# A change to a kernel

A Trainium2 kernel in raw Bass for eight cores. Each change is traced through the code before it is run; then its result is given, and at the end why.

## The inputs

From the reference program:

~~~python
kernel_name = 'mk_sandwich_d2_jaxref_1024_8b6366'
~~~

The reference program's inputs, by name, type and shape, before any split over the cores:

~~~text
L0_attn_x: float32 [8, 2048, 1024]
L0_attn_wq: float32 [1024, 1024]
L0_attn_bq: float32 [1024]
L0_attn_wk: float32 [1024, 1024]
L0_attn_bk: float32 [1024]
L0_attn_wv: float32 [1024, 1024]
L0_attn_bv: float32 [1024]
L0_attn_wo: float32 [1024, 1024]
L0_attn_bo: float32 [1024]
L0_ffn_Wqkv: float32 [6, 1024, 3072]
L0_ffn_q_scale: float32 [6, 64]
L0_ffn_k_scale: float32 [6, 64]
L0_ffn_Wo: float32 [6, 1024, 1024]
L0_ffn_ln_g: float32 [6, 1024]
L0_ffn_ln_b: float32 [6, 1024]
L0_ffn_W1: float32 [6, 1024, 5460]
L0_ffn_b1: float32 [6, 5460]
L0_ffn_W2: float32 [6, 2730, 1024]
L0_ffn_b2: float32 [6, 1024]
L1_attn_w_qkv: float32 [1024, 3072]
L1_attn_w_out: float32 [1024, 1024]
L1_attn_bandha_gate: float32 [16, 8]
L1_ffn_G1_R: float32 [1, 32, 4, 32]
L1_ffn_G2_R: float32 [4, 16, 1, 16]
L1_ffn_G1_I: float32 [1, 32, 4, 32]
L1_ffn_G2_I: float32 [4, 16, 1, 16]
L1_ffn_bias_real: float32 [512]
L1_ffn_bias_imag: float32 [512]
~~~

## The kernel

This version passes the check below. Parts that the changes do not touch are left out, as marked.

~~~python
import numpy as np
import concourse.bass as bass
import concourse.mybir as mybir
from concourse.bass_utils import run_bass_kernel_spmd
AF = mybir.ActivationFunctionType
OP = mybir.AluOpType
AX = mybir.AxisListType
F32 = mybir.dt.float32
BF16 = mybir.dt.bfloat16
N = 2048
D = 1024
NCH = 8
# ... lines 13 to 19 left out
class Tally:
# ... lines 21 to 24 left out
    def up(self, sem, key, by=1):
        self.count[sem] = self.count.get(sem, 0) + by
        self.new[key] = self.count[sem]
    def now(self, sem):
        return self.count.get(sem, 0)
    def at(self, *key):
        if self.table is None:
            return 1
        return self.table[key]
# ... lines 34 to 81 left out
def host_b3_inputs(inp):
# ... lines 83 to 86 left out
    def build_AB(G1, G2):
        A = np.zeros((4, 512, 512), f)
        B = np.zeros((4, 512, 512), f)
        for c in range(4):
            G1c = G1[0, :, c, :]
            G2c = G2[c, :, 0, :]
            for g in range(16):
                A[c, np.arange(32)[:, None] * 16 + g, np.arange(32)[None, :] * 16 + g] = G1c
            for b in range(32):
                B[c, b * 16 + np.arange(16)[:, None], b * 16 + np.arange(16)[None, :]] = G2c.T
        return np.ascontiguousarray(A), np.ascontiguousarray(B)
# ... lines 98 to 138 left out
    kk, mm = w.shape[-2:]
# ... lines 140 to 144 left out
def place(nc, table):
    k = Kern()
    k.nc = nc
    k.T = Tally(table)
# ... lines 149 to 155 left out
    def at(name, shape, dt, off):
        assert off + size(shape, dt) <= k.limit, name
        return nc.alloc_sbuf_tensor_at(name, shape, dt, offset=off)
# ... lines 159 to 208 left out
    k.lnhx = [xh(k, 0, 0, 1024), k.lnx[:, 0:1024]]
# ... lines 210 to 278 left out
    k.mm = nc.alloc_semaphore("mm")
# ... lines 280 to 313 left out
def xf(k, c, shifted, a, b):
    base = c * CW + 1 - (1 if shifted and c >= 4 else 0)
    return k.xT[:, base + a: base + b]
# ... lines 317 to 328 left out
def ln_act(k, e, tag, kind):
    T = k.T
    bf = kind in ("pre", "postx")
    for c in range(NCH):
        if c:
            e.wait_ge(k.mm, T.at(tag, "stat", c - 1, NIT - 1))
        if bf:
            src = xf(k, c, False, 0, N)
            T.up("act", (tag, "xs", c), 1)
            e.activation(k.lnx[:, :], src, AF.Copy).then_inc(k.act, 1)
        else:
            src = k.subout[:, c * N:(c + 1) * N]
        T.up("act", (tag, "sq", c))
        e.activation(k.lnq[:, :], src, AF.Square).then_inc(k.act, 1)
    immc = k.C["immc"]
    for it in range(NIT):
        e.wait_ge(k.mm, T.at(tag, "stat", NCH - 1, it))
# ... lines 346 to 355 left out
def ln_pe(k, e, tag, kind):
    T = k.T
    for c in range(NCH):
        e.wait_ge(k.act, T.at(tag, "sq", c))
        for it in range(NIT):
# ... lines 361 to 363 left out
            T.up("mm", (tag, "stat", c, it))
# ... lines 365 to 374 left out
def ln_dve(k, e, tag, kind, out_xT=False, gate=None):
    T = k.T
# ... lines 377 to 387 left out
    for i, (c, it) in enumerate(ln_order(kind)):
        tb = k.ln_tmp[i % 2]
        s0, s1 = it * 512, it * 512 + 512
        if kind == "post":
            src = k.subout[:, c * N + s0:c * N + s1]
        else:
            src = xf(k, c, False, s0, s1)
        if i == 0:
            e.wait_ge(k.mm, T.at(tag, "rM", NIT - 1))
        else:
            e.wait_ge(k.dve, T.now("dve"))
        T.up("dve", (tag, "scale", c, it))
        e.tensor_tensor(tb[:, :], src, half_bank(k, it), OP.mult).then_inc(k.dve, 1)
        e.wait_ge(k.dve, T.now("dve"))
        if kind == "pre":
# ... lines 403 to 405 left out
            if out_xT:
# ... lines 407 to 409 left out
                e.tensor_tensor(xf(k, c, False, s0, s1), tb[:, :], k.psm[it][:, :],
                                OP.subtract).then_inc(k.dve, 1)
        else:
# ... lines 413 to 415 left out
            e.wait_ge(k.dve, T.now("dve"))
            T.up("dve", (tag, "out", i))
            e.tensor_tensor(xf(k, c, False, s0, s1), tb[:, :], k.xo[i % 2][:, :], OP.add).then_inc(k.dve, 1)
def ln_sp(k, e, tag, kind, resid, scratch):
    T = k.T
    src = resid.rearrange("(c p) n -> p c n", p=128)
    for i, (c, it) in enumerate(ln_order(kind)):
# ... lines 423 to 427 left out
        e.dma_start(out=k.xo[i % 2][:, :], in_=src[:, c, it * 512:(it + 1) * 512]).then_inc(
            (k.xo0_in, k.xo1_in)[i % 2], 16)
def outproj_pool(k, e, tag, wo, strips_free, first, last):
    T = k.T
# ... lines 432 to 440 left out
    T = k.T
# ... lines 442 to 468 left out
def outproj_act(k, e, tag, bias):
    T = k.T
    for ec in range(8):
        if bias:
            e.wait_ge(k.dve, T.at(tag, "bo", ec))
        for it in range(NIT):
# ... lines 475 to 479 left out
            else:
                e.activation(dst, bank(k, obank(ec, it)), AF.Copy).then_inc(k.act, 1)
def outproj_dve_bias(k, e, tag):
    T = k.T
# ... lines 484 to 488 left out
    T = k.T
# ... lines 490 to 501 left out
def project_pe(k, e, tag, ln):
    T = k.T
    for n in range(64):
# ... lines 505 to 509 left out
        elif n > 7:
# ... lines 511 to 519 left out
    for n in range(32):
# ... lines 521 to 525 left out
        elif n < 8:
            e.wait_ge(k.act, T.at(tag, "ke", 56 + n))
        elif n % 2:
# ... lines 529 to 536 left out
def project_act(k, e, tag, biased):
    T = k.T
    for c in range(NCH):
        for it in range(NIT):
# ... lines 541 to 546 left out
            else:
                e.activation(dst, bank(k, n % 8), AF.Copy).then_inc(k.act, 1)
    for n in range(0, 32, 2):
# ... lines 550 to 552 left out
        e.activation(k.va[:, sc * 1024 + nh * 512:sc * 1024 + (nh + 1) * 512], bank(k, n % 8),
                     AF.Copy).then_inc(k.act, 1)
def project_dve(k, e, tag, biased):
    T = k.T
# ... lines 557 to 585 left out
    T = k.T
# ... lines 587 to 596 left out
    T = k.T
    _, h, hf = slots[i]
# ... lines 599 to 610 left out
    T = k.T
    _, h, n = slots[i]
    p, jc, hf = i % 2, n // 2, n % 2
# ... lines 614 to 622 left out
    T = k.T
# ... lines 624 to 640 left out
    T = k.T
# ... lines 642 to 656 left out
def b0_act(k, e):
    T = k.T
# ... lines 659 to 684 left out
    e.wait_ge(k.act, T.now("act"))
    ln_act(k, e, "b0ln2", "post")
def b0_rsum_act(k, e, h, it):
    T = k.T
# ... lines 689 to 692 left out
    elif h:
# ... lines 694 to 702 left out
    T = k.T
# ... lines 704 to 713 left out
    T = k.T
# ... lines 715 to 723 left out
    T = k.T
# ... lines 725 to 734 left out
    T = k.T
# ... lines 736 to 743 left out
    T = k.T
# ... lines 745 to 758 left out
    T = k.T
# ... lines 760 to 770 left out
def b0_dve(k, e):
    T = k.T
# ... lines 773 to 787 left out
    e.wait_ge(k.dve, T.now("dve"))
# ... lines 789 to 797 left out
    for h in range(H):
        for g in range(4):
# ... lines 800 to 806 left out
            elif g == 1 and h + 1 < H:
                b0_aug_copy_dve(k, e, h + 1)
            elif g == 3 and h + 1 < H:
# ... lines 810 to 816 left out
    e.wait_ge(k.dve, T.now("dve"))
    ln_dve(k, e, "b0ln2", "post")
def b0_pool(k, e):
    T = k.T
# ... lines 821 to 834 left out
    T = k.T
# ... lines 836 to 845 left out
    T = k.T
# ... lines 847 to 850 left out
def pieces(u, hf, t):
    if u == "A":
        out = [(-2, 0, 128, 0), (0, 0, 384, 128)]
    elif u == "B":
# ... lines 855 to 862 left out
def b1_tables_sp(k, e, l):
    T = k.T
# ... lines 865 to 868 left out
    for hf in range(2):
        if hf:
            e.wait_ge(k.dve, T.at("b1", "qk", l, 0, 7, 3))
        elif l:
# ... lines 873 to 877 left out
    T = k.T
# ... lines 879 to 887 left out
def wv_pool(k, e, l, hf, nh):
    T = k.T
    if hf:
        e.wait_ge(k.mm, T.at("b1", "wo", l, 0, 15))
    elif l:
        e.wait_ge(k.act, T.at("lnh", "gain", l - 1, 1, 15))
# ... lines 894 to 898 left out
def sq_pool(k, e, l, hf, c, g):
    T = k.T
# ... lines 901 to 905 left out
    elif g < 2:
# ... lines 907 to 912 left out
def b1_attn_pool(k, e, l):
    T = k.T
    for hf in range(2):
# ... lines 916 to 920 left out
        for c in range(NCH):
# ... lines 922 to 925 left out
            elif hf == 0:
# ... lines 927 to 937 left out
def proj_pe(k, e, l, hf, c, g):
    T = k.T
# ... lines 940 to 943 left out
    elif hf:
        e.wait_ge(k.dve, T.at("b1", "wor", l, 0, 15))
    elif l:
# ... lines 947 to 956 left out
def n2_pe(k, e, l, hf, c, g):
    T = k.T
    e.wait_ge(k.pool, T.at("b1", "sq", l, hf, c, g))
    if g == 0:
        if c:
            e.wait_ge(k.dve, T.at("b1", "t2", l, hf, c - 1, 3))
        elif hf:
            e.wait_ge(k.dve, T.at("b1", "wor", l, 0, 14))
        elif l:
            e.wait_ge(k.dve, T.at("b1", "w2r", l - 1, 1, 7, 0))
    T.up("mm", ("b1", "n2", l, hf, c, g))
    e.matmul(bank(k, 6)[32 * g:32 * g + 32, :], k.C["nsel"][:, :], k.sq[g % 2][:, :],
             start=True, stop=True).then_inc(k.mm, 1)
def rep_pe(k, e, l, hf, c, g):
    T = k.T
    e.wait_ge(k.act, T.at("b1", "rf", l, hf, c))
    if g:
        e.wait_ge(k.dve, T.at("b1", "t2", l, hf, c, g - 1))
    T.up("mm", ("b1", "rep", l, hf, c, g))
    e.matmul(bank(k, 6), k.C["nrep"][32 * g:32 * g + 32, :], k.rf[32 * g:32 * g + 32, :],
             start=True, stop=True).then_inc(k.mm, 1)
def swap_pe(k, e, l, hf, c, g):
    T = k.T
    e.wait_ge(k.dve, T.at("b1", "t0", l, hf, c, g))
    T.up("mm", ("b1", "swap", l, hf, c, g))
    e.matmul(bank(k, 6), k.C["swap"][:, :], k.t0[g % 2][:, :], start=True, stop=True).then_inc(k.mm, 1)
def vbanks(hf):
    return 4 if hf else 6
def v_pe(k, e, l, hf, n):
    T = k.T
    nh, sc = n // 8, n % 8
    if sc == 0:
        e.wait_ge((k.wv0_in, k.wv1_in)[nh], T.at("b1", "wv", l, hf if nh else 0, nh))
    nb = vbanks(hf)
    if n >= nb:
        e.wait_ge(k.act, T.at("b1", "v", l, hf, n - nb))
    elif hf:
        e.wait_ge(k.dve, T.at("b1", "wor", l, 0, 8 + n))
    elif l:
        e.wait_ge(k.dve, T.at("b1", "w2r", l - 1, 1, 4 + n // 2, n % 2))
    a = hf * 1024 + sc * 128
    for kc in range(NCH):
        i = e.matmul(bank(k, n % nb), xh(k, kc, a, a + 128, True), k.wv[nh][:, kc * 512:(kc + 1) * 512],
                     start=(kc == 0), stop=(kc == NCH - 1))
    T.up("mm", ("b1", "vmm", l, hf, n))
    i.then_inc(k.mm, 1)
def scores_pe(k, e, l, hf, c, t, u):
    T = k.T
    n = unit(c, t, u)
    if n == 0:
        e.wait_ge(k.act, T.at("b1", "v", l, hf, 15))
    elif n > 1:
        e.wait_ge(k.act, T.at("b1", "exp", l, hf, n - 2))
    if u == "A":
        e.wait_ge(k.dve, T.at("b1", "qk", l, hf, c, 2 * t + 1))
    for j, q0, w, o in pieces(u, hf, t):
        for par in range(2):
            r = slice(par * 64, par * 64 + 64)
            kk = 4 * t + j
            key = k.ktail[r, c * 256 + 256 + kk * 128:c * 256 + 384 + kk * 128] if kk < 0 else \
                k.kq[c % 2][r, kk * 128:(kk + 1) * 128]
            q = c * 1024 + t * 512 + q0
            i = e.matmul(bank(k, 2 * (n % 2) + par)[:, o:o + w], key, k.qo[r, q:q + w], start=True, stop=True)
    T.up("mm", ("b1", "st", l, hf, n))
    i.then_inc(k.mm, 1)
def pv_pe(k, e, l, hf, c, t, u):
    T = k.T
    n = unit(c, t, u)
    e.wait_ge(k.dve, T.at("b1", "mask", l, hf, n))
    if u == "A" and c + t == 0 and hf:
        e.wait_ge(k.dve, T.at("lnh", "mr", l, 0, 1))
    if u == "A" and c + t:
        e.wait_ge(k.dve, T.at("b1", "fo", l, hf, c - (t == 0), 1 - t))
    ps = pieces(u, hf, t)
    for i, (j, q0, w, o) in enumerate(ps):
        slot = (hf * 8 + 4 * t + j) % 10
        for out, ones in ((4, False), (5, True)):
            for par in range(2):
                h = 2 * c + par
                lhs = k.C["ones64"][:, :] if ones else k.vt[:, slot * 1024 + h * 64:slot * 1024 + (h + 1) * 64]
                i_ = e.matmul(bank(k, out)[par * 64:par * 64 + 64, q0:q0 + w], lhs,
                              k.E3[n % 3][:, par * 512 + o:par * 512 + o + w],
                              start=(u == "A" and i == 0), stop=(u == "C" and i == len(ps) - 1),
# ... lines 1040 to 1059 stand in the diff
        b = bank(k, 4 + 2 * hf + i)
        e.matmul(b, k.C["statA"][:, :], k.lnhx[hf][:, i * 512:i * 512 + 512], start=(c == 0), stop=False)
        m = e.matmul(b, k.C["statB"][:, :], k.lnhq[hf][:, i * 512:i * 512 + 512], start=False, stop=(c == 7))
    T.up("mm", ("lnh", "stat", l, hf, c))
    m.then_inc(k.mm, 1)
def lnh_chain_act(k, e, l, hf):
    T = k.T
    immc = k.C["immc"]
    e.wait_ge(k.mm, T.at("lnh", "stat", l, hf, 7))
    for i in range(2):
        T.up("act", ("lnh", "msq", l, hf, i))
        e.activation(k.f12[hf][i][0:64, :], bank(k, 4 + 2 * hf + i)[0:64, :], AF.Square,
                     scale=immc[0:64, 2:3]).then_inc(k.act, 1)
    for i in range(2):
        e.wait_ge(k.dve, T.at("lnh", "var", l, hf, i))
        T.up("act", ("lnh", "lnv", l, hf, i))
        e.activation(k.f12[hf][i][0:64, :], k.f12[hf][i][64:128, :], AF.Ln, bias=immc[0:64, 0:1]).then_inc(k.act, 1)
        e.wait_ge(k.act, T.at("lnh", "lnv", l, hf, i))
        T.up("act", ("lnh", "rstd", l, hf, i))
        e.activation(k.f12[hf][i][64:128, :], k.f12[hf][i][0:64, :], AF.Exp, scale=immc[0:64, 1:2]).then_inc(k.act, 1)
def lnh_chain_dve(k, e, l, hf):
    T = k.T
    for i in range(2):
        f, b = k.f12[hf][i], bank(k, 4 + 2 * hf + i)
        e.wait_ge(k.act, T.at("lnh", "msq", l, hf, i))
        T.up("dve", ("lnh", "var", l, hf, i))
        e.scalar_tensor_tensor(f[64:128, :], b[64:128, :], 1.0 / D, f[0:64, :], OP.mult, OP.subtract).then_inc(k.dve, 1)
    for i in range(2):
        f, b = k.f12[hf][i], bank(k, 4 + 2 * hf + i)
        e.wait_ge(k.act, T.at("lnh", "rstd", l, hf, i))
        T.up("dve", ("lnh", "mr", l, hf, i))
        e.scalar_tensor_tensor(f[0:64, :], b[0:64, :], 1.0 / D, f[64:128, :], OP.mult, OP.mult).then_inc(k.dve, 1)
def lnh_banks(k, hf, i):
    b = 6 if hf or i else 4
    return bank(k, b), bank(k, b + 1)
def lnh_rep_pe(k, e, l, hf, i):
    T = k.T
    f = k.f12[hf][i]
    rr, mm = lnh_banks(k, hf, i)
    e.wait_ge(k.dve, T.at("lnh", "mr", l, hf, 1))
    if hf == 0 and i:
        e.wait_ge(k.dve, T.at("b1", "t2", l, 1, 7, 3))
        e.wait_ge(k.act, T.at("b1", "raw", l, 1, 7, 3))
    elif hf == 0:
        e.wait_ge(k.dve, T.at("b1", "fo", l, 1, 7, 1))
    elif i:
        e.wait_ge(k.dve, T.at("lnh", "sub", l, 1, 0, 7))
    e.matmul(rr, k.C["rep64f"][64:128, :], f[64:128, :], start=True, stop=True)
    T.up("mm", ("lnh", "rep", l, hf, i))
    e.matmul(mm, k.C["rep64f"][0:64, :], f[0:64, :], start=True, stop=True).then_inc(k.mm, 1)
def lnh_apply_dve(k, e, l, hf, i, c):
    T = k.T
    n = c + 8 * (i if hf else 1 - i)
    tb = k.gb[hf][n % 4]
    rr, mm = lnh_banks(k, hf, i)
    a = hf * 1024 + i * 512
    if n > 3:
        e.wait_ge(k.act, T.at("lnh", "gain", l, hf, n - 4))
    if c == 0:
        e.wait_ge(k.mm, T.at("lnh", "rep", l, hf, i))
    T.up("dve", ("lnh", "mul", l, hf, i, c))
    e.tensor_tensor(tb[:, :], xf(k, c, True, a, a + 512), rr, OP.mult).then_inc(k.dve, 1)
    e.wait_ge(k.dve, T.at("lnh", "mul", l, hf, i, c))
    T.up("dve", ("lnh", "sub", l, hf, i, c))
    e.tensor_tensor(tb[:, :], tb[:, :], mm, OP.subtract).then_inc(k.dve, 1)
def lnh_gain_act(k, e, l, hf, i, c):
    T = k.T
    n = c + 8 * (i if hf else 1 - i)
    a = hf * 1024 + i * 512
    w = l * NCH + c
    e.wait_ge(k.dve, T.at("lnh", "sub", l, hf, i, c))
    T.up("act", ("lnh", "gain", l, hf, n))
    e.activation(xh(k, c, a, a + 512), k.gb[hf][n % 4][:, :], AF.Identity,
                 bias=k.st["lnb"][:, w:w + 1], scale=k.st["lng"][:, w:w + 1]).then_inc(k.act, 1)
def b1_attn_pe(k, e, l):
    T = k.T
    for hf in range(2):
        for g in range(4):
            proj_pe(k, e, l, hf, 0, g)
            v_pe(k, e, l, hf, g)
        v_pe(k, e, l, hf, 4)
        v_pe(k, e, l, hf, 5)
        if l == 0 and hf == 0:
            e.wait_ge(k.const_in, T.at("const"))
        for g in range(4):
            n2_pe(k, e, l, hf, 0, g)
        v_pe(k, e, l, hf, 6)
        v_pe(k, e, l, hf, 7)
        if hf:
            lnh_stat_pe(k, e, l, 0, 0)
            lnh_stat_pe(k, e, l, 0, 1)
        for g in range(4):
            rep_pe(k, e, l, hf, 0, g)
            v_pe(k, e, l, hf, 8 + 2 * g)
            swap_pe(k, e, l, hf, 0, g)
            proj_pe(k, e, l, hf, 1, g)
            v_pe(k, e, l, hf, 9 + 2 * g)
            if hf:
                lnh_stat_pe(k, e, l, 0, 2 + g)
        if hf:
            lnh_stat_pe(k, e, l, 0, 6)
            lnh_stat_pe(k, e, l, 0, 7)
        for c in range(NCH):
# ... lines 1163 to 1173 stand in the diff
            scores_pe(k, e, l, hf, c, 0, "C")
            if rot:
                rep_pe(k, e, l, hf, c + 1, 0)
            pv_pe(k, e, l, hf, c, 0, "B")
            scores_pe(k, e, l, hf, c, 1, "A")
            if pro:
                proj_pe(k, e, l, hf, c + 2, 1)
            if rot:
                swap_pe(k, e, l, hf, c + 1, 0)
            pv_pe(k, e, l, hf, c, 0, "C")
            if rot:
                rep_pe(k, e, l, hf, c + 1, 1)
            scores_pe(k, e, l, hf, c, 1, "B")
            if pro:
                proj_pe(k, e, l, hf, c + 2, 2)
            if rot:
                swap_pe(k, e, l, hf, c + 1, 1)
            pv_pe(k, e, l, hf, c, 1, "A")
            scores_pe(k, e, l, hf, c, 1, "C")
            if rot:
                rep_pe(k, e, l, hf, c + 1, 2)
            if pro:
                proj_pe(k, e, l, hf, c + 2, 3)
            if rot:
                swap_pe(k, e, l, hf, c + 1, 2)
            pv_pe(k, e, l, hf, c, 1, "B")
            if rot:
                rep_pe(k, e, l, hf, c + 1, 3)
            pv_pe(k, e, l, hf, c, 1, "C")
            if rot:
                swap_pe(k, e, l, hf, c + 1, 3)
        if hf:
            lnh_rep_pe(k, e, l, 0, 0)
        nb = 4 if hf else 8
        for j in range(16):
            ec, t = j // 2, j % 2
            if t == 0:
                e.wait_ge((k.wo0_in, k.wo1_in, k.wo2_in, k.wo3_in)[ec % 4], T.at("b1", "woin", l, hf, ec))
            if j >= nb:
                e.wait_ge(k.dve, T.at("b1", "wor", l, hf, j - nb))
            for dc in range(NCH):
                if j < 2 and dc == 7:
                    e.wait_ge(k.dve, T.at("b1", "fo", l, hf, 7, t))
                i = e.matmul(bank(k, j % nb), k.wo4[ec % 4][:, dc * 128:(dc + 1) * 128],
                             k.qo[:, dc * 1024 + t * 512:dc * 1024 + (t + 1) * 512],
                             start=(dc == 0), stop=(dc == NCH - 1))
            T.up("mm", ("b1", "wo", l, hf, j))
            i.then_inc(k.mm, 1)
def raw_act(k, e, l, hf, c, g):
    T = k.T
    e.wait_ge(k.mm, T.at("b1", "proj", l, hf, c, g))
    if c > 1:
        e.wait_ge(k.dve, T.at("b1", "t0", l, hf, c - 2, g))
        e.wait_ge(k.pool, T.at("b1", "sq", l, hf, c - 2, g))
    elif hf or l:
        pl, ph = (l, 0) if hf else (l - 1, 1)
        e.wait_ge(k.dve, T.at("b1", "t0", pl, ph, 6 + c, g))
    T.up("act", ("b1", "raw", l, hf, c, g))
    e.activation(k.raw[c % 2 * 4 + g][:, :], bank(k, 7), AF.Copy).then_inc(k.act, 1)
def v_act(k, e, l, hf, n):
    T = k.T
    nh, sc = n // 8, n % 8
    slot = (hf * 8 + sc) % 10
    e.wait_ge(k.mm, T.at("b1", "vmm", l, hf, n))
    T.up("act", ("b1", "v", l, hf, n))
    e.activation(k.vt[:, slot * 1024 + nh * 512:slot * 1024 + (nh + 1) * 512], bank(k, n % vbanks(hf)),
                 AF.Copy).then_inc(k.act, 1)
def rf_act(k, e, l, hf, c):
    T = k.T
    e.wait_ge(k.dve, T.at("b1", "n2m", l, hf, c))
    T.up("act", ("b1", "lnn", l, hf, c))
    e.activation(k.n2m[:, :], k.n2m[:, :], AF.Ln).then_inc(k.act, 1)
    e.wait_ge(k.act, T.at("b1", "lnn", l, hf, c))
    if c:
        e.wait_ge(k.mm, T.at("b1", "rep", l, hf, c - 1, 3))
    T.up("act", ("b1", "rf", l, hf, c))
    e.activation(k.rf[:, :], k.n2m[:, :], AF.Exp, scale=k.C["immc"][:, 1:2]).then_inc(k.act, 1)
def exp_act(k, e, l, hf, c, t, u):
    T = k.T
    n = unit(c, t, u)
    o = used(u, hf, t)
    e.wait_ge(k.mm, T.at("b1", "st", l, hf, n))
    if n > 2:
        e.wait_ge(k.mm, T.at("b1", "pv", l, hf, n - 3))
    T.up("act", ("b1", "exp", l, hf, n))
    e.activation(k.E3[n % 3][:, :].rearrange("p (a q) -> p a q", a=2)[:, :, o:512],
                 k.pbig[n % 2][:, :].rearrange("p (a q) -> p a q", a=2)[:, :, o:512], AF.Exp).then_inc(k.act, 1)
def rsum_act(k, e, l, hf, c, t):
    T = k.T
    e.wait_ge(k.mm, T.at("b1", "pv", l, hf, unit(c, t, "C")))
    if c + t:
        e.wait_ge(k.dve, T.at("b1", "fo", l, hf, c - (t == 0), 1 - t))
    T.up("act", ("b1", "lns", l, hf, c, t))
    e.activation(k.rs[:, :], bank(k, 5), AF.Ln).then_inc(k.act, 1)
    e.wait_ge(k.act, T.at("b1", "lns", l, hf, c, t))
    T.up("act", ("b1", "rs", l, hf, c, t))
    e.activation(k.rs[:, :], k.rs[:, :], AF.Exp, scale=k.C["immc"][:, 6:7]).then_inc(k.act, 1)
def b1_attn_act(k, e, l):
    for hf in range(2):
        for g in range(4):
            raw_act(k, e, l, hf, 0, g)
            v_act(k, e, l, hf, g)
        v_act(k, e, l, hf, 4)
        v_act(k, e, l, hf, 5)
        rf_act(k, e, l, hf, 0)
# ... lines 1279 to 1295 stand in the diff
            if rot:
                rf_act(k, e, l, hf, c + 1)
            exp_act(k, e, l, hf, c, 0, "A")
            exp_act(k, e, l, hf, c, 0, "B")
            if pro:
                raw_act(k, e, l, hf, c + 2, 0)
            exp_act(k, e, l, hf, c, 0, "C")
            exp_act(k, e, l, hf, c, 1, "A")
            if pro:
                raw_act(k, e, l, hf, c + 2, 1)
            rsum_act(k, e, l, hf, c, 0)
            exp_act(k, e, l, hf, c, 1, "B")
            if pro:
                raw_act(k, e, l, hf, c + 2, 2)
# ... lines 1310 to 1321 stand in the diff
def n2m_dve(k, e, l, hf, c):
    T = k.T
    e.wait_ge(k.mm, T.at("b1", "n2", l, hf, c, 3))
    if c:
        e.wait_ge(k.act, T.at("b1", "rf", l, hf, c - 1))
    T.up("dve", ("b1", "n2m", l, hf, c))
    e.tensor_scalar_max(k.n2m[:, :], bank(k, 6), 1e-24).then_inc(k.dve, 1)
def mask_dve(k, e, l, hf, c, t, u):
    T = k.T
    n = unit(c, t, u)
    o = used(u, hf, t)
    a, b = (max(o, 128), 384) if u == "C" else (o, 512)
    E = k.E3[n % 3][:, :].rearrange("p (a q) -> p a q", a=2)[:, :, a:b]
    m = k.P1["m" + u][:, a:b].unsqueeze(1).to_broadcast([128, 2, b - a])
    e.wait_ge(k.act, T.at("b1", "exp", l, hf, n))
    T.up("dve", ("b1", "mask", l, hf, n))
    e.tensor_tensor(E, E, m, OP.mult).then_inc(k.dve, 1)
def t0_dve(k, e, l, hf, c, g):
    T = k.T
    scol = k.st["qsc" if g % 2 == 0 else "ksc"][:, l:l + 1]
    e.wait_ge(k.mm, T.at("b1", "rep", l, hf, c, g))
    T.up("dve", ("b1", "t0", l, hf, c, g))
    e.scalar_tensor_tensor(k.t0[g % 2][:, :], k.raw[c % 2 * 4 + g][:, :], scol, bank(k, 6),
                           OP.mult, OP.mult).then_inc(k.dve, 1)
def t1_dve(k, e, l, hf, c, g):
    T = k.T
    A = k.rt["rtAq" if g % 2 == 0 else "rtAk"][:, g // 2 * 512:(g // 2 + 1) * 512]
    if c == 0 and g == 0:
        e.wait_ge(k.tab_in, T.at("b1", "tab", l, hf))
    e.wait_ge(k.dve, T.at("b1", "t0", l, hf, c, g))
    T.up("dve", ("b1", "t1", l, hf, c, g))
    e.tensor_tensor(k.t1[:, :], k.t0[g % 2][:, :], A, OP.mult).then_inc(k.dve, 1)
def rot_dve(k, e, l, hf, c, g):
    T = k.T
    t = g // 2
    B = k.rt["rtBq" if g % 2 == 0 else "rtBk"][:, t * 512:(t + 1) * 512]
    e.wait_ge(k.mm, T.at("b1", "swap", l, hf, c, g))
    T.up("dve", ("b1", "t2", l, hf, c, g))
    e.tensor_tensor(k.t2[:, :], bank(k, 6), B, OP.mult).then_inc(k.dve, 1)
    if g % 2 == 0:
        out = k.qo[:, c * 1024 + t * 512:c * 1024 + (t + 1) * 512]
        if c == 0 and t == 0 and (hf or l):
            pl, ph = (l, 0) if hf else (l - 1, 1)
            e.wait_ge(k.mm, T.at("b1", "wo", pl, ph, 15))
    else:
        out = k.kq[c % 2][:, t * 512:(t + 1) * 512]
    e.wait_ge(k.dve, T.at("b1", "t2", l, hf, c, g))
    if g == 3 and hf == 0:
        e.tensor_tensor(k.ktail[:, c * 256:(c + 1) * 256], k.t1[:, 256:512], k.t2[:, 256:512],
                        OP.add).then_inc(k.dve, 1)
        T.up("dve", ("b1", "kt", l, hf, c, g))
    T.up("dve", ("b1", "qk", l, hf, c, g))
    e.tensor_tensor(out, k.t1[:, :], k.t2[:, :], OP.add).then_inc(k.dve, 1)
def fo_dve(k, e, l, hf, c, t):
    T = k.T
    e.wait_ge(k.act, T.at("b1", "rs", l, hf, c, t))
    T.up("dve", ("b1", "fo", l, hf, c, t))
    e.tensor_tensor(k.qo[:, c * 1024 + t * 512:c * 1024 + (t + 1) * 512], bank(k, 4), k.rs[:, :],
                    OP.mult).then_inc(k.dve, 1)
def b1_attn_dve(k, e, l):
# ... lines 1382 to 1392 stand in the diff
            if rot:
                n2m_dve(k, e, l, hf, c + 1)
            mask_dve(k, e, l, hf, c, 0, "A")
            mask_dve(k, e, l, hf, c, 0, "B")
            if rot:
                t0_dve(k, e, l, hf, c + 1, 0)
                t1_dve(k, e, l, hf, c + 1, 0)
            mask_dve(k, e, l, hf, c, 0, "C")
# ... lines 1401 to 1406 stand in the diff
            fo_dve(k, e, l, hf, c, 0)
# ... lines 1408 to 1413 stand in the diff
            mask_dve(k, e, l, hf, c, 1, "C")
            if rot:
                rot_dve(k, e, l, hf, c + 1, 2)
                t0_dve(k, e, l, hf, c + 1, 3)
# ... lines 1418 to 1433 stand in the diff
            T.up("dve", ("b1", "wor", l, hf, j))
            e.tensor_tensor(x, x, bank(k, j % nb), OP.add).then_inc(k.dve, 1)
def b1_ffn_pool(k, e, l):
    T = k.T
    for hf in range(2):
        for mc in range(NMC):
            n = hf * NMC + mc
            if n > 2:
                e.wait_ge(k.mm, T.at("b1", "ag", l, (n - 3) // NMC, (n - 3) % NMC, 1))
            elif mc == 0:
                e.wait_ge(k.dve, T.at("b1", "qk", l, 1, 7, 3))
            elif mc == 2:
                e.wait_ge(k.mm, T.at("b1", "pv", l, 1, 47))
            T.up(f"w1s{n % 3}_in", ("b1", "w1", l, hf, mc), 16)
            e.dma_start(out=k.w1s[n % 3][:, :].rearrange("p (g kc m) -> p g kc m", g=2, m=128),
                        in_=k.W1p[l, mc]).then_inc((k.w1s0_in, k.w1s1_in, k.w1s2_in)[n % 3], 16)
            if mc == 5 or mc == 6:
                ec = mc - 5
                if hf:
                    e.wait_ge(k.mm, T.at("b1", "w2", l, 0, 6 + ec, 1))
                else:
                    e.wait_ge(k.act, T.at("lnh", "gain", l, 0, 15))
                T.up(f"w2s{ec}_in", ("b1", "w2in", l, hf, ec), 16)
                e.dma_start(out=k.w2s[ec][:, :].rearrange("p (kc m) -> p kc m", m=128),
                            in_=k.W2p[l, ec]).then_inc((k.w2s0_in, k.w2s1_in)[ec], 16)
        if hf and l + 1 < DEPTH:
            wv_pool(k, e, l + 1, 0, 0)
            wv_pool(k, e, l + 1, 0, 1)
            wqk_pool(k, e, l + 1, 0, 0)
            wqk_pool(k, e, l + 1, 0, 1)
        for ec in range(2, 8):
            e.wait_ge(k.mm, T.at("b1", "w2", l, hf, ec - 2, 1))
            T.up(f"w2s{ec % 2}_in", ("b1", "w2in", l, hf, ec), 16)
            e.dma_start(out=k.w2s[ec % 2][:, :].rearrange("p (kc m) -> p kc m", m=128),
                        in_=k.W2p[l, ec]).then_inc((k.w2s0_in, k.w2s1_in)[ec % 2], 16)
def b1_ffn_pe(k, e, l):
    T = k.T
    for hf in range(2):
        t0 = hf * 1024
        for n in range(2 * NMC):
            mc, it = n // 2, n % 2
            b = (hf * NMC + mc) % 3
            if it == 0:
                e.wait_ge((k.w1s0_in, k.w1s1_in, k.w1s2_in)[b], T.at("b1", "w1", l, hf, mc))
            np = 4 if hf else 3
            if n >= np:
                e.wait_ge(k.dve, T.at("b1", "m", l, hf, n - np))
            elif hf and n < 2:
                e.wait_ge(k.dve, T.at("b1", "w2r", l, 0, 6 + n, 1))
                e.wait_ge(k.act, T.at("lnh", "gain", l, 1, 15))
            elif n == 0:
                e.wait_ge(k.act, T.at("lnh", "gain", l, 0, 15))
                e.wait_ge(k.dve, T.at("b1", "wor", l, 1, 15))
            for g in range(2):
                for kc in range(NCH):
                    o = g * 1024 + kc * 128
                    i = e.matmul(bank(k, 2 * (n % np) + g), k.w1s[b][:, o:o + 128],
                                 xh(k, kc, t0 + it * 512, t0 + it * 512 + 512),
                                 start=(kc == 0), stop=(kc == NCH - 1))
            T.up("mm", ("b1", "ag", l, hf, mc, it))
            i.then_inc(k.mm, 1)
            if hf == 0 and n % 2 and 3 <= n < 19:
                lnh_stat_pe(k, e, l, 1, n // 2 - 1)
        for ec in range(8):
            e.wait_ge((k.w2s0_in, k.w2s1_in)[ec % 2], T.at("b1", "w2in", l, hf, ec))
            for it in range(2):
                j = ec * 2 + it
                nb = 8 if hf else 6
                if j >= nb:
                    e.wait_ge(k.dve, T.at("b1", "w2r", l, hf, (j - nb) // 2, it))
                elif hf:
                    e.wait_ge(k.dve, T.at("b1", "m", l, hf, 40 + j // 2))
                else:
                    e.wait_ge(k.dve, T.at("b1", "m", l, hf, (42, 43, 41)[j // 2]))
                if hf == 0 and j % 8 == 0:
                    lnh_rep_pe(k, e, l, 1, j // 8)
                for kc in range(NMC):
                    if ec == 0 and kc == NMC - 1:
                        e.wait_ge(k.dve, T.at("b1", "m", l, hf, 42 + it))
                    i = e.matmul(bank(k, j % nb), k.w2s[ec % 2][:, kc * 128:(kc + 1) * 128],
                                 k.Mst[:, kc * 1024 + it * 512:kc * 1024 + (it + 1) * 512],
                                 start=(kc == 0), stop=(kc == NMC - 1))
                T.up("mm", ("b1", "w2", l, hf, ec, it))
                i.then_inc(k.mm, 1)
def b1_ffn_act(k, e, l):
    T = k.T
    for hf in range(2):
        for n in range(2 * NMC):
            mc, it = n // 2, n % 2
            e.wait_ge(k.mm, T.at("b1", "ag", l, hf, mc, it))
            if n > 3:
                e.wait_ge(k.dve, T.at("b1", "m", l, hf, n - 4))
            elif hf:
                e.wait_ge(k.dve, T.at("b1", "m", l, 0, 40 + n))
            T.up("act", ("b1", "gel", l, hf, n))
# ... lines 1529 to 1535 stand in the diff
                c = n // 4
                e.wait_ge(k.dve, T.at("b1", "w2r", l, 0, c, 1))
                T.up("act", ("b1", "xb", l, 0, c))
                e.activation(xh(k, c, 0, 1024), xf(k, c, False, 0, 1024), AF.Copy).then_inc(k.act, 1)
        for n in range(0 if hf else 16):
            lnh_gain_act(k, e, l, 1, n // 8, n % 8)
    if l + 1 < DEPTH:
        for c in range(NCH):
            e.wait_ge(k.dve, T.at("b1", "w2r", l, 1, c, 1))
            T.up("act", ("b1", "xb", l, 1, c))
            e.activation(xh(k, c, 1024, N), xf(k, c, False, 1024, N), AF.Copy).then_inc(k.act, 1)
def b1_ffn_dve(k, e, l):
    T = k.T
    for hf in range(2):
        t0 = hf * 1024
        for n in range(2 * NMC):
            mc, it = n // 2, n % 2
            e.wait_ge(k.act, T.at("b1", "gel", l, hf, n))
            if n == 0 and hf:
                e.wait_ge(k.mm, T.at("b1", "w2", l, 0, 7, 1))
            T.up("dve", ("b1", "m", l, hf, n))
            e.scalar_tensor_tensor(k.Mst[:, mc * 1024 + it * 512:mc * 1024 + (it + 1) * 512],
# ... lines 1558 to 1564 stand in the diff
                if hf == 0:
                    lnh_apply_dve(k, e, l, 1, ec // 4, (2 * ec + it) % 8)
                e.wait_ge(k.mm, T.at("b1", "w2", l, hf, ec, it))
                x = xf(k, ec, False, t0 + it * 512, t0 + it * 512 + 512)
                T.up("dve", ("b1", "w2r", l, hf, ec, it))
                e.scalar_tensor_tensor(x, bank(k, (ec * 2 + it) % (8 if hf else 6)),
                                       k.st["b2s"][:, l * NCH + ec:l * NCH + ec + 1], x,
                                       OP.add, OP.add).then_inc(k.dve, 1)
def b1_pe(k, e):
    ln_pe(k, e, "b1ln1", "pre")
    for l in range(DEPTH):
        b1_attn_pe(k, e, l)
        b1_ffn_pe(k, e, l)
    ln_pe(k, e, "b1ln2", "postx")
def b1_act(k, e):
    T = k.T
    e.wait_ge(k.dve, T.at("b1", "x0z"))
    ln_act(k, e, "b1ln1", "pre")
    for l in range(DEPTH):
        b1_attn_act(k, e, l)
        b1_ffn_act(k, e, l)
    e.wait_ge(k.dve, T.at("b1", "w2r", 5, 1, 7, 1))
    ln_act(k, e, "b1ln2", "postx")
def b1_dve(k, e):
    T = k.T
    e.wait_ge(k.dve, T.now("dve"))
    e.memset(k.xT[:, :].rearrange("p (c w) -> p c w", w=CW)[:, :, 0:1], 0.0).then_inc(k.dve, 1)
    T.up("dve", ("b1", "x0z"))
    ln_dve(k, e, "b1ln1", "pre", out_xT=True, gate=("spill", 0))
    e.wait_ge(k.dve, T.now("dve"))
    for l in range(DEPTH):
        b1_attn_dve(k, e, l)
        b1_ffn_dve(k, e, l)
        e.wait_ge(k.dve, T.now("dve"))
    ln_dve(k, e, "b1ln2", "postx")
def b1_pool(k, e):
    for l in range(DEPTH):
        b1_attn_pool(k, e, l)
        b1_ffn_pool(k, e, l)
def b2_units():
    return [(c, it, j) for c in range(NCH) for it in range(NIT) for j in range(4 * it + 4)]
def b2_from(it, j):
    return max(0, 128 * (j - 4 * it))
def b2_pool(k, e):
    T = k.T
    for c in range(NCH):
        if c > 1:
            e.wait_ge(k.act, T.at("b2", "gate", c - 2))
        else:
            e.wait_ge(k.mm, T.at("b1", "w2", 5, 1, 7, 1))
        T.up(f"gl{c % 2}_in", ("b2", "glog", c), 16)
        e.dma_start(out=k.glog[c % 2][:, :], in_=k.glogd[c]).then_inc((k.gl0_in, k.gl1_in)[c % 2], 16)
    project_pool(k, e, "b2", k.w2qk, k.w2v, "b2ln1")
    outproj_pool(k, e, "b2", k.wout2, (k.mm, T.at("b2", "qk", 63)), 0, 8)
def b2_scores_pe(k, e, n):
    T = k.T
    c, it, j = b2_units()[n]
    o = b2_from(it, j)
    if n < 2:
        e.wait_ge(k.act, T.at("b2", "ve", 30))
        e.wait_ge(k.dve, T.at("b2", "ve", 31))
    else:
        e.wait_ge(k.act, T.at("b2", "exp", n - 2))
    for par in range(2):
        r = slice(par * 64, par * 64 + 64)
        i = e.matmul(k.pbig[n % 2][:, par * 512 + o:par * 512 + 512],
                     k.subout[r, c * N + j * 128:c * N + (j + 1) * 128],
                     k.OT[r, c * N + it * 512 + o:c * N + (it + 1) * 512], start=True, stop=True)
    T.up("mm", ("b2", "st", n))
    i.then_inc(k.mm, 1)
def b2_pv_pe(k, e, n):
    T = k.T
    c, it, j = b2_units()[n]
    o = b2_from(it, j)
    p = it % 2
    if j >= 4 * it:
        e.wait_ge(k.dve, T.at("b2", "mask", n))
    else:
        e.wait_ge(k.act, T.at("b2", "exp", n))
    if j == 0 and 4 * c + it > 1:
# ... lines 1645 to 1655 left out
    T = k.T
# ... lines 1657 to 1667 left out
    T = k.T
# ... lines 1669 to 1672 left out
def b2_act(k, e):
    T = k.T
# ... lines 1675 to 1688 left out
    e.wait_ge(k.act, T.now("act"))
    ln_act(k, e, "b2ln2", "post")
def b2_dve(k, e):
    T = k.T
    e.wait_ge(k.dve, T.now("dve"))
# ... lines 1694 to 1712 left out
    e.wait_ge(k.dve, T.now("dve"))
    ln_dve(k, e, "b2ln2", "post")
def b2_finish_dve(k, e, c, it, last):
    T = k.T
    p = it % 2
    e.wait_ge(k.mm, T.at("b2", "pv", last))
    e.wait_ge(k.dve, T.now("dve"))
# ... lines 1720 to 1725 left out
def b3_pool(k, e):
    T = k.T
    for hf, (A, B) in enumerate((("AR", "BR"), ("AI", "BI"))):
        for cc in range(4):
# ... lines 1730 to 1733 left out
            elif n == 0:
                e.wait_ge(k.dve, T.at("b2ln2", "out", 31))
            T.up(f"a3{b}_in", ("b3", "a", n), 16)
            e.dma_start(out=k.a3[b][:, :].rearrange("p (kc m) -> p kc m", m=512),
                        in_=k.G3[A][cc].rearrange("(kc p) m -> p kc m", p=128)).then_inc((k.a30_in, k.a31_in)[b], 16)
            T.up(f"b3{b}_in", ("b3", "b", n), 16)
            e.dma_start(out=k.b3[b][:, :].rearrange("p (kc m) -> p kc m", m=512),
                        in_=k.G3[B][cc].rearrange("(kc p) m -> p kc m", p=128)).then_inc((k.b30_in, k.b31_in)[b], 16)
def b3_terms(k, hf):
    return ((k.wr, 0), (k.wineg, 4)) if hf == 0 else ((k.wi, 0), (k.wr, 4))
def b3_pe(k, e):
    T = k.T
    for hf in range(2):
# ... lines 1747 to 1760 left out
    for hf in range(2):
        for oc in range(4):
            for it in range(NIT):
# ... lines 1764 to 1766 left out
                elif it == 0:
# ... lines 1768 to 1777 left out
def b3_act(k, e):
    T = k.T
    for hf, dst in ((0, k.wr), (1, k.wi)):
        for mc in range(4):
            e.wait_ge(k.mm, T.at("b3", "w", hf * 4 + 3, mc))
            T.up("act", ("b3", "wr" if hf == 0 else "wi", mc))
            e.activation(dst[:, mc * 512:(mc + 1) * 512], k.psm[mc][:, :], AF.Copy).then_inc(k.act, 1)
# ... lines 1785 to 1789 left out
    e.wait_ge(k.act, T.now("act"))
# ... lines 1791 to 1799 left out
    e.wait_ge(k.act, T.now("act"))
    ln_act(k, e, "b3ln2", "post")
def b3_dve(k, e):
    T = k.T
    e.wait_ge(k.dve, T.now("dve"))
# ... lines 1805 to 1827 left out
    T = k.T
# ... lines 1829 to 1903 left out
~~~

## The check

Each version is built for the chip and then run in the instruction-level simulator with its race detector on. The run must end, and the outputs must be finite and agree with the reference within bounds. A version can fail by a data race, a semaphore race, a deadlock, NaN or inf, wrong values, a read of memory that it has not written, or a refusal by the build. The simulator fills memory that was never written with NaN and refuses most reads of bytes that still belong to an earlier tile.

## Change 1, to the kernel above

~~~diff
--- before.py
+++ after.py
@@ -1040,20 +1040,27 @@
                               skip_group_check=True)
     T.up("mm", ("b1", "pv", l, hf, n))
     i_.then_inc(k.mm, 1)
-def lnh_cast_act(k, e, l, hf, c):
+def lnh_cast_dve(k, e, l, hf, c):
+    T = k.T
+    if c:
+        e.wait_ge(k.mm, T.at("lnh", "stat", l, hf, c - 1))
+    else:
+        e.wait_ge(k.dve, T.now("dve"))
+    T.up("dve", ("lnh", "xs", l, hf, c))
+    e.tensor_copy(k.lnhx[hf], xf(k, c, True, hf * 1024, hf * 1024 + 1024)).then_inc(k.dve, 1)
+def lnh_square_act(k, e, l, hf, c):
     T = k.T
     if c:
         e.wait_ge(k.mm, T.at("lnh", "stat", l, hf, c - 1))
     else:
         e.wait_ge(k.dve, T.at("b1", "wor", l, hf, 15))
     src = xf(k, c, True, hf * 1024, hf * 1024 + 1024)
-    e.activation(k.lnhx[hf], src, AF.Copy).then_inc(k.act, 1)
-    T.up("act", ("lnh", "xs", l, hf, c))
     e.activation(k.lnhq[hf], src, AF.Square).then_inc(k.act, 1)
     T.up("act", ("lnh", "sq", l, hf, c))
 def lnh_stat_pe(k, e, l, hf, c):
     T = k.T
     e.wait_ge(k.act, T.at("lnh", "sq", l, hf, c))
+    e.wait_ge(k.dve, T.at("lnh", "xs", l, hf, c))
     if c == 0 and hf:
         e.wait_ge(k.dve, T.at("lnh", "sub", l, 0, 1, 7))
     for i in range(2):
@@ -1163,11 +1170,11 @@
             rot, pro = c < 7, c < 6
             if hf and c == 7:
                 lnh_rep_pe(k, e, l, 0, 1)
+            scores_pe(k, e, l, hf, c, 0, "A")
+            scores_pe(k, e, l, hf, c, 0, "B")
             if rot:
                 for g in range(4):
                     n2_pe(k, e, l, hf, c + 1, g)
-            scores_pe(k, e, l, hf, c, 0, "A")
-            scores_pe(k, e, l, hf, c, 0, "B")
             if pro:
                 proj_pe(k, e, l, hf, c + 2, 0)
             pv_pe(k, e, l, hf, c, 0, "A")
@@ -1279,17 +1286,17 @@
         v_act(k, e, l, hf, 6)
         v_act(k, e, l, hf, 7)
         if hf:
-            lnh_cast_act(k, e, l, 0, 0)
-            lnh_cast_act(k, e, l, 0, 1)
+            lnh_square_act(k, e, l, 0, 0)
+            lnh_square_act(k, e, l, 0, 1)
         for g in range(4):
             v_act(k, e, l, hf, 8 + 2 * g)
             raw_act(k, e, l, hf, 1, g)
             v_act(k, e, l, hf, 9 + 2 * g)
             if hf:
-                lnh_cast_act(k, e, l, 0, 2 + g)
+                lnh_square_act(k, e, l, 0, 2 + g)
         if hf:
-            lnh_cast_act(k, e, l, 0, 6)
-            lnh_cast_act(k, e, l, 0, 7)
+            lnh_square_act(k, e, l, 0, 6)
+            lnh_square_act(k, e, l, 0, 7)
             lnh_chain_act(k, e, l, 0)
         for c in range(NCH):
             rot, pro = c < 7, c < 6
@@ -1310,12 +1317,9 @@
             exp_act(k, e, l, hf, c, 1, "C")
             if pro:
                 raw_act(k, e, l, hf, c + 2, 3)
-            if hf and c == 7:
-                for x in range(4):
-                    lnh_gain_act(k, e, l, 0, 1, x)
             rsum_act(k, e, l, hf, c, 1)
         if hf:
-            for x in range(4, 8):
+            for x in range(8):
                 lnh_gain_act(k, e, l, 0, 1, x)
             for x in range(NCH):
                 lnh_gain_act(k, e, l, 0, 0, x)
@@ -1382,11 +1386,17 @@
     T = k.T
     for hf in range(2):
         n2m_dve(k, e, l, hf, 0)
+        if hf:
+            lnh_cast_dve(k, e, l, 0, 0)
         for g in range(4):
             t0_dve(k, e, l, hf, 0, g)
             t1_dve(k, e, l, hf, 0, g)
+            if hf:
+                lnh_cast_dve(k, e, l, 0, 1 + g)
             rot_dve(k, e, l, hf, 0, g)
         if hf:
+            for x in range(5, 8):
+                lnh_cast_dve(k, e, l, 0, x)
             lnh_chain_dve(k, e, l, 0)
         for c in range(NCH):
             rot = c < 7
@@ -1401,6 +1411,8 @@
             if rot:
                 rot_dve(k, e, l, hf, c + 1, 0)
             mask_dve(k, e, l, hf, c, 1, "A")
+            if hf and c == 7:
+                lnh_apply_dve(k, e, l, 0, 1, 0)
             if rot:
                 t0_dve(k, e, l, hf, c + 1, 1)
                 t1_dve(k, e, l, hf, c + 1, 1)
@@ -1408,6 +1420,8 @@
             if rot:
                 rot_dve(k, e, l, hf, c + 1, 1)
             mask_dve(k, e, l, hf, c, 1, "B")
+            if hf and c == 7:
+                lnh_apply_dve(k, e, l, 0, 1, 1)
             if rot:
                 t0_dve(k, e, l, hf, c + 1, 2)
                 t1_dve(k, e, l, hf, c + 1, 2)
@@ -1418,16 +1432,14 @@
                 t1_dve(k, e, l, hf, c + 1, 3)
                 rot_dve(k, e, l, hf, c + 1, 3)
             if hf and c == 7:
-                for x in range(4):
-                    lnh_apply_dve(k, e, l, 0, 1, x)
+                lnh_apply_dve(k, e, l, 0, 1, 2)
             fo_dve(k, e, l, hf, c, 1)
-        if hf:
-            for x in range(4, 8):
-                lnh_apply_dve(k, e, l, 0, 1, x)
         nb = 4 if hf else 8
         for j in range(16):
-            if hf and j % 2 == 1:
-                lnh_apply_dve(k, e, l, 0, 0, j // 2)
+            if hf and j < 5:
+                lnh_apply_dve(k, e, l, 0, 1, 3 + j)
+            elif hf and 7 <= j < 15:
+                lnh_apply_dve(k, e, l, 0, 0, j - 7)
             e.wait_ge(k.mm, T.at("b1", "wo", l, hf, j))
             a = hf * 1024 + j % 2 * 512
             x = xf(k, j // 2, False, a, a + 512)
@@ -1529,7 +1541,7 @@
             e.activation(k.tg[n % 4][:, :], bank(k, 2 * (n % (4 if hf else 3)) + 1), AF.Gelu,
                          bias=k.st["b1gs"][:, l * NMC + mc:l * NMC + mc + 1]).then_inc(k.act, 1)
             if hf == 0 and n % 2 == 0 and n < 16:
-                lnh_cast_act(k, e, l, 1, n // 2)
+                lnh_square_act(k, e, l, 1, n // 2)
             elif hf == 0 and n == 43:
                 lnh_chain_act(k, e, l, 1)
             if hf and n % 4 == 3 and n < 32 and l + 1 < DEPTH:
@@ -1558,7 +1570,9 @@
                                    bank(k, 2 * (n % (4 if hf else 3))),
                                    k.st["b1as"][:, l * NMC + mc:l * NMC + mc + 1], k.tg[n % 4][:, :],
                                    OP.add, OP.mult).then_inc(k.dve, 1)
-            if hf == 0 and n == 43:
+            if hf == 0 and n % 2 == 0 and n < 16:
+                lnh_cast_dve(k, e, l, 1, n // 2)
+            elif hf == 0 and n == 43:
                 lnh_chain_dve(k, e, l, 1)
         for ec in range(8):
             for it in range(2):
~~~

### Trace

**1. The diff, hunk by hunk.**
- Cast split: `lnh_cast_act` becomes `lnh_cast_dve` (Vector writes `k.lnhx[hf]`, key `xs`, now on semaphore `dve`) and `lnh_square_act` (ACT writes `k.lnhq[hf]`, key `sq`). `lnh_stat_pe` gains a wait on `dve` for `xs`.
- `b1_attn_pe`: `n2_pe` for c+1 (bank 6) moves behind `scores_pe` A and B (banks 0-3).
- `b1_attn_act`: the eight casts become squares. The gains of half 0, i=1 all run after the c loop.
- `b1_attn_dve`: casts 0, 1+g and 5..7 are inserted in half 1. The i=1 applies move to c=7 (x=0,1,2) and j=0..4 (x=3..7). The i=0 applies move to j=7..14.
- `b1_ffn_act` and `b1_ffn_dve`: square and cast of half 1 at even n below 16.

**2. The cast's operands.** `e.tensor_copy(k.lnhx[hf], xf(...))` reads SBUF and writes SBUF on Vector; the tier table in the Trainium skill's page "VectorE: DVE Perf Modes" covers SBUF `tensor_copy`. The tile `lnhx[0]` is `xh(k, 0, 0, 1024)`, so it overwrites chunk 0 of the first half of `xh`. Could a half 0 projection still be reading it? Before this point Vector has waited `T.at("b1", "wo", l, 0, 15)`, a matmul group that PE issues after every half 0 projection. The Trainium skill's TensorE page says that matmuls complete in program order, so those reads are over. Half 1 `v_pe` reads chunk 0 from column 1024 upwards, which does not overlap.

**3. Read after write on `xT`.** Cast 0 takes `e.wait_ge(k.dve, T.now("dve"))`. This covers `wor(l,0,15)`, the last write to its source, and the later casts follow it in the same queue. The skill's warning that DRAIN does not make a same-engine read safe is met by this wait.

**4. `n2_pe` behind the scores.** Scores A of chunk c is unit 6c and B is 6c+1. They wait `exp` n-2, that is 6c-2 and 6c-1, both exponentials of chunk c-1. ACT issues those before `rf_act(c+1)`, which is the instruction that depends on the moved `n2`. Neither score waits on anything after `rf(c+1)`. At c=0, unit 0 waits `v` 15 and unit 1 has no `exp` wait. Bank 6 is still guarded by the `t2(c,3)` wait at g=0. This move adds no cycle.

**5. Half 1 prologue, in each engine's order.** The new `xs` wait ties PE to Vector, so the lists are set side by side for l=0, hf=1.

PE, from `b1_attn_pe`:
- proj(0,0..3) with v 0..3, then v 4, v 5
- n2(0, 0..3)
- v 6, v 7
- `lnh_stat_pe(k, e, l, 0, 0)`
- `lnh_stat_pe(k, e, l, 0, 1)`
- then the g loop: rep(0,0), v 8, swap(0,0), proj(1,0), v 9, stat 2, and so on

Vector, from `b1_attn_dve`:
- n2m(0)
- cast 0
- g=0: `t0_dve`, `t1_dve`, cast 1, `rot_dve`
- g=1: `t0_dve`, `t1_dve`, cast 2, `rot_dve`, and so on

**6. Does stat 0 go through?** It needs `sq` 0 from ACT and `xs` 0 from Vector. n2m(0) waits `n2(l,1,0,3)`, which PE has issued. Cast 0 follows with only the `T.now("dve")` wait. ACT reaches square 0 after v 7, whose matmul is issued. So stat 0 runs.

**7. Does stat 1 go through?** PE executes `e.wait_ge(k.dve, T.at("lnh", "xs", l, 0, 1))`. That count is raised by cast 1. In the diff, cast 1 is `lnh_cast_dve(k, e, l, 0, 1 + g)` at g=0, placed after `t0_dve(k, e, l, hf, 0, 0)` and `t1_dve`.

The first of these begins with `e.wait_ge(k.mm, T.at("b1", "rep", l, hf, c, g))`, here rep(l,1,0,0). PE issues rep(0,0) inside the g loop, which starts after stat 1. So PE waits at stat 1 for cast 1, cast 1 stands behind t0(0,0) in Vector's queue, and t0(0,0) waits for rep(0,0), which stands behind stat 1 in PE's queue.

**8. Can either wait be met another way?** Let V be the `dve` count after cast 0. Then t0(0,0) makes V+1, t1(0,0) makes V+2, and cast 1 makes V+3. PE wants V+3 while the semaphore stands at V. On `mm`, let M be the count after stat 0; stat 1 makes M+1 and rep(0,0) makes M+2. Vector wants M+2 while the semaphore stands at M. In the printed code `dve` is raised by Vector instructions and `mm` by PE matmuls, and `up` only adds. The queues are in order for this purpose: the TensorE page limits its reordering to LDWEIGHTS, and Vector is strict FIFO. The two stat calls before the loop are context, not in any hunk, so their place is unchanged. The former code had no such cycle, because the cast stood on ACT, where v 7, cast 0 and cast 1 come before anything that depends on rep.

**9. ACT at the stall.** Square 1 waits stat 0 and completes. Next ACT does v 8, which waits a matmul behind stat 1. It therefore stops too and releases nothing.

**10. Remaining hunks.** In the FFN, cast c sits at n=2c and waits stat c-1, which PE issues after ag 2c+1. That ag waits `m` n-3, that is m(2c-2), already written before the cast. For c=1, ag 3 waits m 0; for c=7, ag 15 waits m 12. No cycle stands there.

The applies cover x=0..7 for i=1 (0, 1, 2, then 3..7 at j=0..4) and 0..7 for i=0 (j=7..14). Apply 3 has n=3 and no gain wait. Apply 4 at j=1 waits gain 0, which ACT reaches after rsum(7,1); the final `fo` on Vector is earlier. These places close.

**11. Weighing.** The only fault found is the cycle of step 7. It does not depend on timing and is met in the first layer's half 1, before any output is written. No race or illegal operand was found ahead of it. The forecast is that the kernel locks up, with PE at stat 1 and Vector at t0(0,0).

Verdict before the run: it deadlocks (chance of passing: 3 in 100).

### Result

The version deadlocked.

~~~text
DeadlockException: Deadlock detected!
simulate(): machine quiescent with 5 timeline(s) still parked — deadlock:
  Core 0: PE waits for DVE, DVE waits for PE.
  Core 0: PE is stuck at I-8925 (EventSemaphore, just before kernel.py:1068): dve (Sem102) is 1326 and must be >= 1329. DVE I-57378 (TensorScalarPtr, kernel.py:1348) would add 1, but comes 1 instruction after I-57377, where DVE is stuck; 4357 more instructions would add to it.
  Core 0: DVE is stuck at I-57377 (EventSemaphore, just before kernel.py:1348): mm (Sem100) is 1329 and must be >= 1331. PE I-8929 (Matmult, kernel.py:1069) would add 1, but comes 4 instructions after I-8925, where PE is stuck; 4670 more instructions would add to it.
  Core 0: PL is stuck at I-782 (EventSemaphore, just before kernel.py:912): act (Sem101) is 1052 and must be >= 1054. ACT I-46721 (Activation, kernel.py:1246) would add 1, but comes 1 instruction after I-46720, where ACT is stuck; 3111 more instructions would add to it.
  Core 0: ACT is stuck at I-46720 (EventSemaphore, just before kernel.py:1246): mm (Sem100) is 1329 and must be >= 1332. PE I-8929 (Matmult, kernel.py:1069) would add 1, but comes 4 instructions after I-8925, where PE is stuck; 4670 more instructions would add to it.
  Core 0: SP is stuck at I-284 (EventSemaphore, just before kernel.py:875): mm (Sem100) is 1329 and must be >= 1708. PE I-8929 (Matmult, kernel.py:1069) would add 1, but comes 4 instructions after I-8925, where PE is stuck; 4670 more instructions would add to it.
~~~

## Trying a fix

Step 7 finds it: PE at stat 1 wants dve 1329 (cast 1) against 1326, while DVE at t0(0,0) wants mm 1331 (rep) against 1329. Casts 2 to 4 repeat the slip: stat 2+g precedes rep(0,g+1), so cast 2+g must stand within iteration g.

~~~diff
--- before.py
+++ after.py
@@ -1389,12 +1389,13 @@
         if hf:
             lnh_cast_dve(k, e, l, 0, 0)
+            lnh_cast_dve(k, e, l, 0, 1)
         for g in range(4):
             t0_dve(k, e, l, hf, 0, g)
             t1_dve(k, e, l, hf, 0, g)
             if hf:
-                lnh_cast_dve(k, e, l, 0, 1 + g)
+                lnh_cast_dve(k, e, l, 0, 2 + g)
             rot_dve(k, e, l, hf, 0, g)
         if hf:
-            for x in range(5, 8):
+            for x in range(6, 8):
                 lnh_cast_dve(k, e, l, 0, x)
             lnh_chain_dve(k, e, l, 0)
~~~

Casts 0 and 1 now precede t0(0,0), and cast 2+g waits only for stat 1+g, which PE issues before rep(0,g) or, at g=0, before the loop. Casts 6 and 7 follow swap(0,3). All eight casts remain, in order. The risk lies in what the deadlock hid: the earlier applies, the FFN casts, or a tile alias in left-out lines that orders ACT but not Vector. The printed waits close those places, so a pass is likely. Chance of passing: 86 in 100.

The patched version passed the check.

The pass confirms that moving casts 1 to 5 one place earlier removes the cycle and shows no further fault; the version was not run on a chip. The patch cures the fault and gives up no part of the change. "must stand within iteration g" is too strong: cast 2+g could stand in iteration g+1 ahead of `t0_dve`, and cast 5 could stay behind the loop. Later stats on PE, with their squares, would also do. The try's "The printed waits close those places" cannot hold for a tile alias in left-out lines; for that one only the pass speaks.

## Why change 1 failed

The deciding rule comes from the code and the message: each queue here is held at its wait, and the increment each needs stands behind the other's wait. Before the change copies 0 and 1 stood on ACT ahead of everything there that waits for PE work at or behind rep(0,0), and copy 2+g stood behind v 9+2g, whose matmul PE issues before stat 2+g.

A chip would likely hang too (not run): the Trainium skill's hang page names an unsatisfiable set of semaphore waits as a usual cause.

The trace in hindsight. The forecast was right, and by the true cause. Steps 7 and 8 decided it, and both hold. Step 9's stop at v 8 holds too. One detail of step 3 is false: it calls `wor(l,0,15)` the last write to cast 0's source, but by `xf(k, j // 2, False, a, a + 512)` that one writes chunk 7, and chunk 0 of half 0 is last written by `wor(l,0,1)`. The wait covers both, so the step's conclusion stands. Step 2 leans on `xh`, and step 4 on `unit`, whose definitions are left out. The deadlock does not test step 10, and steps 2 and 4 only up to the stall; the pass of the patched version, which keeps the lines they judge, closes them for the check only. The trace named cast 1 alone; the same slip at casts 2 to 4 was found only in the try.

To carry over. When a producer moves to another in-order queue, list both engines' instructions side by side and check that each new wait's increment does not stand behind something that itself waits, directly or through other engines, for what the waiting engine issues later. Do this for every trip of the loop.
